# A change to a kernel

A Trainium2 kernel in raw Bass. Each change is traced through the code before it is run; then its result is given, and at the end why.

## The kernel

This version passes the check below. Parts that the changes do not touch are left out, as marked.

~~~python
import math
from contextlib import ExitStack
import concourse.bass as bass
from concourse import mybir
P = 128
F32 = mybir.dt.float32
I32 = mybir.dt.int32
U32 = mybir.dt.uint32
ALU = mybir.AluOpType
ACT = mybir.ActivationFunctionType
AX = mybir.AxisListType
EPS = 1e-5
GT = 4
# ... lines 14 to 60 stand in the diff
    NT = src.shape[1]
    NG = NT // GT
    DK = D // P
    NE, _, H = w1.shape
    HK = H // P
    R = D + 2
    NJ_ALL = (2 * NP + NE * (P - 1)) // P
    CAP = NP + P
# ... lines 69 to 78 stand in the diff
        return nc.values_load_multi_w_load_instructions(row, engines=[engine], min_val=0, max_val=most, **check)[1]
    unchecked = {"skip_runtime_bounds_check_because": "worked out on the chip from node numbers, within these bounds"}
    with ExitStack() as ctx:
        def sb(name, shape, dt=F32):
            return ctx.enter_context(nc.sbuf_tensor(name, shape, dt))
        def sem(name):
            return ctx.enter_context(nc.semaphore(name))
        bank = [ctx.enter_context(nc.psum_tensor(f"bank{i}", [P, 512], F32)) for i in range(8)]
        turned_b, hidden_b, result_b, sums_b, product_b, small_b = bank[2:8]
# ... lines 88 to 91 left out
        w1_of = [heap[:, behind + s * DK * H:behind + (s + 1) * DK * H].rearrange("p (k h) -> p k h", k=DK) for s in range(XW)]
        behind += XW * DK * H
        hid = [heap[:, behind + s * H:behind + (s + 1) * H].rearrange("p (k t) -> p k t", k=HK) for s in range(2)]
        assert behind + 2 * H <= NB * D
        agg = sb("agg", [P, NB + 1, D + 1])
        ring = sb("ring", [P, GS * GT, D + 1])
        onehot = sb("onehot", [P, GS, GT, P])
# ... lines 99 to 103 left out
        wr_sb = sb("wr_sb", [P, DK, NE])
        br_sb = sb("br_sb", [P, NE])
# ... lines 106 to 122 left out
        inside = sb("inside", [P, NT])
# ... lines 124 to 127 left out
        block_i = sb("block_i", [1, NG], I32)
# ... lines 129 to 141 left out
        rows = [sb(f"rows{s}", [P, 2, R]) for s in range(XP)]
        slot_i = [sb(f"slot_i{s}", [P, 2], I32) for s in range(XP)]
        sums_t = [sb(f"sums_t{s}", [P, 2 * DK, P]) for s in range(2)]
        normal_t = [sb(f"normal_t{s}", [P, DK, P]) for s in range(2)]
# ... lines 146 to 149 left out
        logits = [sb(f"logits{s}", [P, NE]) for s in range(2)]
# ... lines 151 to 169 left out
        list_f = sb("list_f", [1, 2, NJ_ALL])
        list_i = sb("list_i", [1, NJ_ALL, 2], I32)
        end_i = sb("end_i", [1, NE], I32)
        spread = [sb(f"spread{c}", [P, NE]) for c in range(2)]
# ... lines 174 to 180 stand in the diff
        var_ready, root_ready, stats_ready, feat_ready = (sem(n) for n in ("var_ready", "root_ready", "stats_ready", "feat_ready"))
        table_out = sem("table_out")
        trash_out = sem("trash_out")
        base_ready, base_bc, miss_sum, miss_bc, miss_ready = (
            sem(n) for n in ("base_ready", "base_bc", "miss_sum", "miss_bc", "miss_ready"))
        chain = sem("chain")
        gathered = [sem(f"gathered{q}") for q in range(GS)]
        hot_ready, summed, added = (sem(n) for n in ("hot_ready", "summed", "added"))
# ... lines 189 to 191 left out
        class Pass:
            def __init__(self, name, planned):
                self.planned = planned
                def one(n):
                    return sem(f"{name}_{n}")
                def ring_of(n, depth):
                    return [sem(f"{name}_{n}{s}") for s in range(depth if planned else 1)]
                self.sums_set = one("sums_set")
                self.sums_turned = one("sums_turned")
                self.sums_copied = one("sums_copied")
                self.produced = one("produced")
                self.x1_set = one("x1_set")
                self.moments = one("moments")
                self.root = one("root")
                self.normal = one("normal")
                self.second = one("second")
                self.normal_turned = one("normal_turned")
                self.normal_copied = one("normal_copied")
# ... lines 210 to 214 left out
                self.acc_set = one("acc_set")
# ... lines 216 to 221 left out
                self.hidden = one("hidden")
                self.biased = one("biased")
                self.gelu = one("gelu")
                self.result = one("result")
# ... lines 226 to 230 left out
                self.c_choose = one("c_choose")
                self.c_place = one("c_place")
                self.c_list = one("c_list")
# ... lines 234 to 236 left out
                self.scattered = ring_of("scattered", XP)
                self.row_in = ring_of("row_in", XR)
                self.w1_in = ring_of("w1_in", XW)
            def slot(self, n, depth):
                return n % depth if self.planned else 0
            def use(self, n, depth):
                return n // depth + 1 if self.planned else n + 1
            def freed(self, n, depth):
                return max(n - depth + 1, 0) if self.planned else n
        main, again = Pass("p", True), Pass("r", False)
        d_hidden, d_biased, d_gelu, d_result, d_sum, d_share, d_out = (
            sem(n) for n in ("d_hidden", "d_biased", "d_gelu", "d_result", "d_sum", "d_share", "d_out"))
        LAST = NB - 1
# ... lines 250 to 261 stand in the diff
        @block.sync
        def _(sp):
            def hold(s, v):
                if isinstance(v, int) and v == 0:
                    return
                sp.wait_ge(s, v)
                if not isinstance(v, int):
                    sp.sem_inc(gate_sp, 1)
# ... lines 270 to 282 left out
            sp.dma_start(wr_sb[:, :, :], w_r.rearrange("(k p) n -> p k n", p=P)).then_inc(small_in, 16)
            sp.dma_start(br_sb[:, :], b_r.broadcast_to([P, NE])).then_inc(small_in, 16)
# ... lines 285 to 288 left out
            sp.dma_start(rows_tab[NE * CAP:NE * CAP + P, :], empty_row[:, :]).then_inc(trash_out, 16)
            sp.wait_ge(table_out, 16 * LC_N)
            def load_nodes(S, n, b):
                s = S.slot(n, XF)
                hold(S.normal, S.freed(n, XF))
# ... lines 294 to 296 left out
            def store_x1(S, n, b):
                s = S.slot(n, XF)
                hold(S.x1_set, n + 1)
                sp.dma_start(nodes(out, b), xf[s][:, :]).then_inc(S.x1_out[s], 16)
            def all_placed(S, n):
                if S.planned:
                    for m in range(max(n - XP + 1, 0), n + 1):
                        sp.wait_ge(S.scattered[m % XP], 32 * (m // XP + 1))
                else:
                    sp.wait_ge(S.scattered[0], 32 * (n + 1))
            def close_lists(S, n_lists):
                sp.wait_ge(S.listed, n_lists)
                for e0 in range(0, NE, 4):
                    ends = load_values(mybir.EngineType.SP, end_i[0:1, e0:e0 + 4], NE * CAP - P, **unchecked)
                    for end in ends:
                        sp.dma_start(rows_tab[bass.ds(end, P), :], empty_row[:, :]).then_inc(S.ends_out, 16)
                sp.wait_ge(S.ends_out, 16 * NE)
            def load_w1(e):
                w = (NJ + e) % XW
                hold(main.hidden, min(NJ + e - XW + 1, NJ))
# ... lines 317 to 329 stand in the diff
            for k in range(HK):
                sp.dma_start(w2_sb[:, k, :, :], w2[:, k * P:(k + 1) * P, :].rearrange("e p d -> p e d")).then_inc(w2_in, 16)
            sp.dma_start(b1_sb[:, :, :], b1).then_inc(b_in, 16)
# ... lines 333 to 344 stand in the diff
                        if c == len(lists) - 1:
# ... lines 346 to 352 stand in the diff
            sp.dma_start(nodes(out, 0), xf[LAST % XF][:, :]).then_inc(d_out, 16)
            sp.wait_ge(trash_out, 32)
            sp.wait_ge(d_out, 16)
            n_miss = sp.value_load(missed_i[0:1, 0:1], min_val=0, max_val=2 * NT * P)
            with sp.If(n_miss > 0):
                sp.wait_ge(edges_done, 1)
                load_nodes(again, 0, 0)
                store_x1(again, 0, 0)
                with sp.Fori(1, NB) as n:
                    load_nodes(again, n, n)
# ... lines 363 to 371 stand in the diff
                if isinstance(v, int) and v == 0:
                    return
                pool.wait_ge(s, v)
                if not isinstance(v, int):
                    pool.sem_inc(gate_pool, 1)
# ... lines 377 to 381 left out
            pool.iota(caps[:, :], [[CAP, NE + 1]], base=0, channel_multiplier=0, **precise).then_inc(consts, 1)
# ... lines 383 to 401 left out
            def gather(t):
                g, q = NG - 1 - t, t % GS
                if t >= GS:
                    pool.wait_ge(summed, t - GS + 1)
                for i in range(GT):
                    k = g * GT + i
                    pool.indirect_dma_start(ring[:, q * GT + i, 0:D], None, table,
                                            bass.IndirectOffsetOnAxis(src_sb[:, k:k + 1], 0)).then_inc(gathered[q], 16)
            def scatter_rows(S, n):
                s = S.slot(n, XP)
                hold(S.second, n + 1)
                hold(S.rows_set, n + 1)
                for c in range(2):
                    pool.indirect_dma_start(rows_tab, bass.IndirectOffsetOnAxis(slot_i[s][:, c:c + 1], 0),
                                            rows[s][:, c, :], None).then_inc(S.scattered[s], 16)
            def x1_stored(S, n):
                if S.planned:
# ... lines 419 to 422 left out
            def add_rows(S, j):
                hold(S.y_added, 16 * j)
                hold(S.y_set, j + 1)
                pool.indirect_dma_start(out, bass.IndirectOffsetOnAxis(row[S.slot(j, XR)][:, D + 1:R].bitcast(I32), 0),
                                        y_out[S.slot(j, XY)][:, :], None, compute_op=ALU.add).then_inc(S.y_added, 16)
            pool.wait_ge(src_in, 16)
            pool.wait_ge(table_out, 16 * LC_N)
            pool.wait_ge(ring_ones, 1)
            seen = -1
# ... lines 432 to 441 stand in the diff
                        pool.wait_ge(trash_out, 32)
                    add_rows(main, j)
            pool.wait_ge(main.y_added, 16 * NJ)
            n_miss = pool.value_load(missed_i[0:1, 0:1], min_val=0, max_val=2 * NT * P)
            with pool.If(n_miss > 0):
                with pool.Fori(0, NT) as t:
                    pool.wait_ge(m_sum, NB * t + 1)
                    pool.tensor_copy(idx[:, 0:1], src_sb[:, bass.ds(t, 1)]).then_inc(m_idx, 1)
                    pool.wait_ge(m_idx, t + 1)
                    pool.sem_inc(gate_pool, 1)
                    pool.indirect_dma_start(ring[:, 0, 0:D], None, table,
                                            bass.IndirectOffsetOnAxis(idx[:, 0:1], 0)).then_inc(m_gathered, 16)
                scatter_rows(again, 0)
                with pool.Fori(1, NB) as n:
                    scatter_rows(again, n)
# ... lines 457 to 462 left out
        def _(act):
            def hold(s, v):
                if isinstance(v, int) and v == 0:
                    return
                act.wait_ge(s, v)
                if not isinstance(v, int):
                    act.sem_inc(gate_act, 1)
# ... lines 470 to 474 left out
            for c in range(LC_N):
                lo, hi = first_of[c], first_of[c + 1]
                act.wait_ge(stats_ready, c + 1)
                for b in range(lo, hi):
                    act.activation(xs[:, b, :], xs[:, b, :], ACT.Identity, bias=nmr[:, b:b + 1],
# ... lines 480 to 483 left out
            def copy_sums(S, n):
                hold(S.produced, S.freed(n, 2))
                hold(S.sums_turned, n + 1)
                act.copy(sums_t[S.slot(n, 2)][:, :, :], sums_b[:, :].rearrange("p (k t) -> p k t", k=2 * DK)).then_inc(S.sums_copied, 1)
            def root(S, n):
                s = S.slot(n, 2)
                hold(S.moments, n + 1)
                act.activation(nscale[s][:, :], nmv[s][:, 1:2], ACT.Sqrt, bias=eps_2[:, 0:1], scale=1.0 + EPS).then_inc(S.root, 1)
            def second_row(S, n):
                s = S.slot(n, XP)
                hold(S.normal, n + 1)
                act.copy(rows[s][:, 1, 0:D], rows[s][:, 0, 0:D]).then_inc(S.second, 1)
            def copy_normal(S, n):
                hold(S.routed, S.freed(n, 2))
                hold(S.normal_turned, n + 1)
# ... lines 499 to 505 stand in the diff
                s = S.slot(n, 2)
                hold(S.lead_set, n + 1)
                act.activation(share[s][:, :], lead[s][:, :], ACT.Tanh, scale=0.5).then_inc(S.shared, 1)
            def copy_row(S, j):
                s = S.slot(j, 2)
                hold(S.hidden, S.freed(j, 2))
                hold(S.row_turned, j + 1)
                for k in range(DK):
                    last = act.activation(row_t[s][:, k, :], turned_b[:, k * P:(k + 1) * P], ACT.Identity,
                                          bias=gb_sb[:, 1, k:k + 1], scale=gb_sb[:, 0, k:k + 1])
                last.then_inc(S.row_copied, 1)
            def gelu(S, j):
                s = S.slot(j, 2)
                hold(S.biased, j + 1)
                act.activation(hid[s], hid[s], ACT.Gelu).then_inc(S.gelu, 1)
            def dense_gelu(e):
# ... lines 522 to 542 stand in the diff
                act.wait_ge(edges_done, 1)
                def finish_again(n):
                    copy_sums(again, n)
                    root(again, n)
                    second_row(again, n)
                    copy_normal(again, n)
                    shares(again, n)
                def tile_again(j):
                    copy_row(again, j)
                    gelu(again, j)
# ... lines 553 to 559 left out
        def _(pe):
            def hold(s, v):
                if isinstance(v, int) and v == 0:
                    return
                pe.wait_ge(s, v)
                if not isinstance(v, int):
                    pe.sem_inc(gate_pe, 1)
# ... lines 567 to 569 left out
            pe.matmul(product_b[:, 0:NG], ones[0:1, :], base_f, start=True, stop=True).then_inc(base_bc, 1)
            pe.wait_ge(miss_sum, 1)
            pe.matmul(small_b[0:1, 0:1], n_missed[:, 0:1], ones[:, 0:1], start=True, stop=True).then_inc(miss_bc, 1)
            pe.wait_ge(ring_ones, 1)
            def turn(to, rows_of):
                for k in range(DK):
                    last = pe.transpose(to[:, k * P:(k + 1) * P], rows_of[:, k * P:(k + 1) * P], ident[:, :])
                return last
            def group(t):
                q = t % GS
                pe.wait_ge(hot_ready, t + 1)
                pe.wait_ge(gathered[q], 16 * GT * (t // GS + 1))
                if t >= 2:
                    pe.wait_ge(added, t - 1)
                for i in range(GT):
# ... lines 585 to 596 stand in the diff
                    turn(sums_b[:, 0:D], sums_again)
                turn(sums_b[:, D:2 * D], ff[s]).then_inc(S.sums_turned, 1)
            def product(S, n):
# ... lines 600 to 605 stand in the diff
                    pe.matmul(product_b[:, D:2 * D], t[:, k, :], wn_sb[:, k, :], start=(k == 0), stop=(k == DK - 1))
                for k in range(DK):
                    pe.matmul(product_b[:, 0:D], t[:, DK + k, :], ws_sb[:, k, :], start=(k == 0), stop=False)
# ... lines 609 to 632 stand in the diff
                hold(S.row_copied, S.freed(j, 1))
                turn(turned_b, row[S.slot(j, XR)]).then_inc(S.row_turned, 1)
            def hidden(S, j):
                w = S.slot(j, XW)
                hold(S.row_copied, j + 1)
                hold(S.w1_in[w], 16 * DK * S.use(j, XW))
                hold(S.biased, S.freed(j, 1))
                for c in range(HK):
                    for k in range(DK):
                        last = pe.matmul(hidden_b[:, c * P:(c + 1) * P], w1_of[w][:, k, c * P:(c + 1) * P],
                                         row_t[S.slot(j, 2)][:, k, :], start=(k == 0), stop=(k == DK - 1))
                last.then_inc(S.hidden, 1)
            def results(S, j):
                s = S.slot(j, 2)
                hold(S.gelu, j + 1)
                hold(S.c_y, S.freed(j, 1))
                e, = load_values(mybir.EngineType.PE, list_i[0:1, bass.ds(j, 1), 0], NE - 1, **unchecked)
                for k in range(HK):
                    last = pe.matmul(result_b[:, 0:D], hid[s][:, k, :],
                                     w2_sb[:, k, bass.ds(e, 1), :].rearrange("p o d -> p (o d)"), start=(k == 0), stop=(k == HK - 1))
                last.then_inc(S.result, 1)
            dense_hidden_b, dense_result_b = (hidden_b, bank[0]), (result_b, bank[1])
            def dense_hidden(e):
                w = (NJ + e) % XW
                if e == 0:
                    pe.wait_ge(main.normal_copied, NB)
                    pe.wait_ge(main.biased, NJ)
                pe.wait_ge(main.w1_in[w], 16 * DK * ((NJ + e) // XW + 1))
                if e >= 2:
                    pe.wait_ge(d_biased, e - 1)
                for c in range(HK):
                    for k in range(DK):
                        last = pe.matmul(dense_hidden_b[e % 2][:, c * P:(c + 1) * P], w1_of[w][:, k, c * P:(c + 1) * P],
                                         normal_t[LAST % 2][:, k, :], start=(k == 0), stop=(k == DK - 1))
                last.then_inc(d_hidden, 1)
            def dense_result(e):
                pe.wait_ge(d_gelu, e + 1)
                if e == 0:
                    pe.wait_ge(main.c_y, NJ)
                if e >= 2:
                    pe.wait_ge(d_sum, 2 * (e - 1))
                for k in range(HK):
                    last = pe.matmul(dense_result_b[e % 2][:, 0:D], hid[e % 2][:, k, :], w2_sb[:, k, e, :],
# ... lines 676 to 705 stand in the diff
            pe.wait_ge(miss_ready, 1)
            n_miss = pe.value_load(missed_i[0:1, 0:1], min_val=0, max_val=2 * NT * P)
            with pe.If(n_miss > 0):
                with pe.Fori(0, NT) as t:
                    pe.wait_ge(m_gathered, 16 * (t + 1))
# ... lines 711 to 717 left out
                def finish_again(n):
                    turn_sums(again, n, n)
                    product(again, n)
                    turn_normal(again, n)
                    router(again, n)
                    place(again, n)
                def tile_again(j):
                    turn_row(again, j)
                    hidden(again, j)
# ... lines 727 to 730 left out
                count(again, 0, NB - 1)
# ... lines 732 to 736 left out
        def _(dve):
            def hold(s, v):
                if isinstance(v, int) and v == 0:
                    return
                dve.wait_ge(s, v)
                if not isinstance(v, int):
                    dve.sem_inc(gate_dve, 1)
# ... lines 744 to 748 left out
            def linker(s, first, count):
                done = [0]
                def after(ins):
                    done[0] += 1
                    assert done[0] <= count
                    ins.then_inc(s, 1)
                    hold(s, first + done[0])
# ... lines 756 to 759 left out
            def moments_of(c):
                lo, hi = first_of[c], first_of[c + 1]
                dve.wait_ge(x_in[c], 16)
                for b in range(lo, hi):
                    last = dve.bn_stats(stats[:, b, :], xs[:, b, :])
                link(last)
                for b in range(lo, hi):
                    last = dve.bn_aggr(mv[:, b, :], stats[:, b, :])
# ... lines 768 to 798 left out
            link(dve.tensor_tensor(down[:, 1:NG], base_i[0:1, 1:NG], base_i[0:1, 0:NG - 1], ALU.is_lt))
            link(dve.tensor_reduce(fine[:, 0:1], down, AX.X, ALU.add))
            link(dve.tensor_tensor(n_missed[0:1, 0:1], n_missed[0:1, 0:1], fine[:, 0:1], ALU.add))
            link(dve.tensor_scalar(block_i[:, :], base_i[0:1, :], 7, None, ALU.arith_shift_right))
            for n in range(NB - 1):
                f, g = NB - 1 - n, NG - 1 - done_at[n]
                last = dve.tensor_copy(claim[:, f - 1:f], block_i[:, g:g + 1])
            link(last)
# ... lines 807 to 813 left out
            dve.tensor_copy(missed_i[:, :], small_b[0:1, 0:1]).then_inc(miss_ready, 1)
            dve.wait_ge(agg_zero, NB + 1)
            def one_hots(t):
                g, q = NG - 1 - t, t % GS
                if t >= GS:
                    dve.wait_ge(summed, t - GS + 1)
# ... lines 820 to 822 left out
            def add_sums(t, blk):
                g = NG - 1 - t
                dve.wait_ge(summed, t + 1)
                if t:
                    dve.wait_ge(added, t)
                for n, mask in ((0, in_first), (1, in_second)):
                    a = agg[:, bass.ds(blk + n, 1), :].rearrange("p o d -> p (o d)")
                    last = dve.scalar_tensor_tensor(out=a, in0=bank[t % 2][:, 0:D + 1], scalar=mask[:, g:g + 1],
                                                    in1=a, op0=ALU.mult, op1=ALU.add)
                last.then_inc(added, 1)
            def degrees(S, n, b):
# ... lines 834 to 840 stand in the diff
                after(dve.reciprocal(ninv[s][:, :], ninv[s][:, :]))
            def x1_sums(S, n):
                s, s2 = S.slot(n, XF), S.slot(n, 2)
                after = linker(S.c_sum, 2 * n, 2)
                hold(S.produced, n + 1)
                after(dve.scalar_tensor_tensor(out=xf[s][:, :], in0=product_b[:, D:2 * D], scalar=ninv[s2][:, 0:1], in1=xf[s][:, :],
                                               op0=ALU.mult, op1=ALU.add))
                dve.tensor_tensor(xf[s][:, :], xf[s][:, :], product_b[:, 0:D], ALU.add).then_inc(S.x1_set, 1)
                hold(S.x1_set, n + 1)
                after(dve.bn_stats(nstats[s2][:, :], xf[s][:, :]))
                dve.bn_aggr(nmv[s2][:, :], nstats[s2][:, :]).then_inc(S.moments, 1)
            def normal(S, n):
                s, s2, p = S.slot(n, XF), S.slot(n, 2), S.slot(n, XP)
                after = linker(S.c_scale, n, 1)
                hold(S.root, n + 1)
                after(dve.reciprocal(nscale[s2][:, :], nscale[s2][:, :]))
                hold(S.scattered[p], 32 * (S.use(n, XP) - 1))
                dve.tensor_scalar(rows[p][:, 0, 0:D], xf[s][:, :], nmv[s2][:, 0:1], nscale[s2][:, 0:1],
                                  ALU.subtract, ALU.mult).then_inc(S.normal, 1)
            def choose(S, n):
                s = S.slot(n, 2)
                after = linker(S.c_choose, 5 * n, 5)
# ... lines 863 to 869 stand in the diff
                after(dve.tensor_copy(top_f[s][:, :], top_i[s][:, 0:2]))
                after(dve.tensor_tensor(choice[s][:, :, :], iota[:, 0:NE].unsqueeze(1).broadcast_to([P, 2, NE]),
                                        top_f[s][:, :].unsqueeze(2).broadcast_to([P, 2, NE]), ALU.is_equal))
                dve.tensor_tensor(both[s][:, :], choice[s][:, 0, :], choice[s][:, 1, :], ALU.add).then_inc(S.chosen, 1)
            def slots(S, n, b):
                s, s2 = S.slot(n, XP), S.slot(n, 2)
                after = linker(S.c_place, 3 * n, 3)
                hold(S.placed, n + 1)
                after(dve.tensor_tensor(places[:, :], small_b[:, D + 16:D + 16 + NE], caps[:, 0:NE], ALU.add))
                after(dve.tensor_tensor(chosen_place[:, :, :], choice[s2][:, :, :],
                                        places[:, :].unsqueeze(1).broadcast_to([P, 2, NE]), ALU.mult))
                dve.tensor_tensor(placed_so_far[:, :], placed_so_far[:, :], both[s2][:, :], ALU.add).then_inc(S.acc_set, 1)
                after(dve.tensor_reduce(slot_f[:, :], chosen_place[:, :, :], AX.X, ALU.add))
                dve.tensor_copy(slot_i[s][:, :], slot_f[:, :])
                dve.tensor_copy(rows[s][:, :, D + 1].bitcast(I32), node_i[:, bass.ds(b, 1)].broadcast_to([P, 2]))
                hold(S.shared, n + 1)
                dve.scalar_tensor_tensor(out=rows[s][:, :, D], in0=signs[:, :], scalar=share[s2][:, 0:1], in1=half[:, :],
                                         op0=ALU.mult, op1=ALU.add).then_inc(S.rows_set, 1)
            def hand_out(S, c, first, upto_n, whole):
                k = upto_n - first
                after = linker(S.c_list, 12 * c, 12)
                dve.wait_ge(S.counted, c + 1)
                counts = small_b[0:1, D + 32:D + 32 + NE]
                if whole:
                    dve.tensor_tensor(end_i[:, :], counts, caps[0:1, 0:NE], ALU.add)
                    after(dve.tensor_scalar(full_i[:, :], counts, float(P - 1), None, ALU.add))
                else:
                    after(dve.tensor_copy(full_i[:, :], counts))
                after(dve.tensor_scalar(full_i[:, :], full_i[:, :], 7, None, ALU.arith_shift_right))
                after(dve.tensor_tensor(fresh[:, :], full_i[:, :], handed[:, :], ALU.subtract))
                after(dve.tensor_tensor_scan(upto[:, 1:], ones[0:1, 0:NE], fresh[:, :], 0.0, ALU.mult, ALU.add))
                after(dve.tensor_scalar(upto[:, 1:], upto[:, 1:], float(k), None, ALU.min))
                after(dve.tensor_tensor(fresh[:, :], handed[:, :], upto[:, 0:NE], ALU.subtract))
                dve.tensor_tensor(handed[:, :], fresh[:, :], upto[:, 1:], ALU.add)
                dve.tensor_copy(tile_0[:, NE:], caps[0:1, NE:])
                after(dve.scalar_tensor_tensor(out=tile_0[:, 0:NE], in0=fresh[:, :], scalar=float(P), in1=caps[0:1, 0:NE],
# ... lines 906 to 915 left out
                dve.tensor_scalar(list_i[:, first:upto_n, 1], list_f[:, 1, 0:k], float(NE * CAP), None, ALU.min).then_inc(S.listed, 1)
# ... lines 917 to 924 left out
            def weighted(S, j, e):
                y = y_out[S.slot(j, XY)]
                after = linker(S.c_y, j, 1)
                hold(S.y_added, 16 * S.freed(j, XY))
                hold(S.result, j + 1)
                after(dve.tensor_tensor(y[:, :], result_b[:, 0:D], b2_sb[:, bass.ds(e, 1), :].rearrange("p o d -> p (o d)"),
                                        ALU.add))
                dve.tensor_scalar(y[:, :], y[:, :], row[S.slot(j, XR)][:, D:D + 1], None, ALU.mult).then_inc(S.y_set, 1)
            dense_hidden_b, dense_result_b = (hidden_b, bank[0]), (result_b, bank[1])
            def dense_shares():
                s = LAST % 2
                dve.wait_ge(main.chosen, NB)
                dve.wait_ge(main.shared, NB)
                after = linker(d_share, 0, 3)
                after(dve.scalar_tensor_tensor(out=two_shares[:, :], in0=signs[:, :], scalar=share[s][:, 0:1], in1=half[:, :],
                                               op0=ALU.mult, op1=ALU.add))
                after(dve.tensor_scalar(spread[0][:, :], choice[s][:, 0, :], two_shares[:, 0:1], None, ALU.mult))
                after(dve.scalar_tensor_tensor(out=spread[1][:, :], in0=choice[s][:, 1, :], scalar=two_shares[:, 1:2],
                                               in1=spread[0][:, :], op0=ALU.mult, op1=ALU.add))
            def dense_bias(e):
                if e == 0:
                    dve.wait_ge(main.result, NJ)
# ... lines 947 to 951 left out
            def dense_sum(e):
                y = xf[LAST % XF][:, :]
# ... lines 954 to 957 left out
                dve.wait_ge(d_sum, 2 * e + 1)
                dve.wait_ge(d_result, e + 1)
                dve.scalar_tensor_tensor(out=y, in0=dense_result_b[e % 2][:, 0:D], scalar=spread[1][:, e:e + 1], in1=y,
# ... lines 961 to 989 stand in the diff
                    if e == 0:
# ... lines 991 to 1003 stand in the diff
                dve.wait_ge(main.y_added, 16 * NJ)
                with dve.Fori(0, NT) as t:
                    with dve.Fori(0, NB) as w:
                        dve.wait_ge(m_sum, NB * t + w + 1)
                        dve.tensor_scalar(onehot[:, 0, 0, :], iota[:, :], missed[:, bass.ds(t, 1)], None,
                                          ALU.is_equal).then_inc(m_hot, 1)
                        dve.wait_ge(m_hot, NB * t + w + 1)
                        m = missed[:, bass.ds(t, 1)]
                        dve.tensor_scalar(m, m, float(-P), None, ALU.add)
                        dve.wait_ge(m_sum, NB * t + w + 2)
                        a = agg[:, bass.ds(w, 1), :].rearrange("p o d -> p (o d)")
# ... lines 1015 to 1019 left out
                def finish_again(n):
                    degrees(again, n, n)
                    x1_sums(again, n)
                    normal(again, n)
                    choose(again, n)
                    slots(again, n, n)
# ... lines 1026 to 1069 left out
~~~

## The check

Each version is built for the chip and then run in the instruction-level simulator with its race detector on. The run must end, and the outputs must be finite and agree with the reference within bounds. A version can fail by a data race, a semaphore race, a deadlock, NaN or inf, wrong values, a read of memory that it has not written, or a refusal by the build. The simulator fills memory that was never written with NaN and refuses most reads of bytes that still belong to an earlier tile.

## Change 1, to the kernel above

~~~diff
--- before.py
+++ after.py
@@ -14,47 +14,61 @@
 GS = 4
 LC = 7
 CHUNKS = (3, *[LC] * 6, 4)
-AHEAD = 4
+AHEAD = 5
 XF = 3
-XP = 5
-XR = 9
+XP = 6
+XR = 10
 XW = 3
 XY = 6
-SCATTER_AT = 11
-ADD_AT = 8
-LATE_SCATTER_AT = 7
-LATE_ADD_AT = 5
 CONSTS = 17
 FIRST_LIST = 4
 LIST_STEP = 4
 FINISH_GAP = 3.45
 TILE_GAP = 1.75
+BLOCK_STEPS = {"turn": (0, 0), "copy": (1, 0), "product": (2, 1), "x1": (3, 1), "root": (3, 1), "normal": (4, 2),
+               "store": (4, 2), "second": (5, 2), "turn_normal": (5, 3), "copy_normal": (6, 3), "router": (7, 4),
+               "choose": (8, 4), "shares": (8, 4), "place": (9, 5), "slots": (10, 5), "count": (11, 6), "list": (12, 6),
+               "scatter": (13, 7)}
+TILE_STEPS = {"turn": (0, 0), "copy": (1, 0), "hidden": (2, 1), "bias": (3, 1), "gelu": (3, 1), "result": (4, 2),
+              "weigh": (5, 2), "add": (9, 5)}
 def plan(NB, NG, NE):
     done_at = []
     for n in range(NB - 1):
         g = int((NG * GT * P * math.sqrt((NB - 1 - n) / NB) - 1024) // (GT * P))
         done_at.append(NG - 1 - max(g, 0))
     done_at.append(NG - 1)
-    finish, scatter = [], []
+    late = NB - 4
+    first = []
     for n in range(NB - 1):
-        finish.append(max(done_at[n] + 1, AHEAD + math.ceil(FINISH_GAP * n), finish[-1] + 3 if finish else 0))
-        scatter.append(finish[n] + (SCATTER_AT if n < NB - 4 else LATE_SCATTER_AT))
-    finish.append(NG)
+        first.append(max(done_at[n] + 2, AHEAD + math.ceil(FINISH_GAP * n), first[-1] + 3 if first else 0))
+    first.append(NG)
+    block_at = {}
+    for step, at in BLOCK_STEPS.items():
+        block_at[step] = []
+        for n in range(NB):
+            slot = first[n] + at[n >= late]
+            block_at[step].append(max(slot, block_at[step][-1] + 1) if n >= late else slot)
     lists = []
     for n in [*range(FIRST_LIST, NB - 3, LIST_STEP), NB - 3]:
         lists.append((n, 2 * (n + 1) - (NE - 1)))
     lists.append((NB - 2, 2 * (NB - 1) + NE * (P - 1) // P))
-    begin, add, list_of = [], [], []
+    begin, tight, list_of = [], [], []
     at = 0.0
     for c, (n, upto) in enumerate(lists):
-        ready = scatter[n] + 2
-        late = c >= len(lists) - 3
+        ready = max(block_at["scatter"][n], block_at["list"][n]) + 2
         for j in range(len(begin), upto):
-            at = max(at + (1.0 if late else TILE_GAP), ready)
+            tight.append(c >= len(lists) - 3)
+            at = max(at + (1.0 if tight[-1] else TILE_GAP), ready)
             begin.append(math.ceil(at))
-            add.append(max(begin[-1] + (LATE_ADD_AT if late else ADD_AT), add[-1] if add else 0))
             list_of.append(c)
-    return done_at, finish, scatter, lists, begin, add, list_of
+    tile_at = {}
+    for step, off in TILE_STEPS.items():
+        tile_at[step] = []
+        at = 0.0
+        for j in range(len(begin)):
+            at = max(begin[j] + off[tight[j]], at + 0.6)
+            tile_at[step].append(math.ceil(at))
+    return done_at, block_at, lists, tile_at, list_of
 def build(nc, x, src, dst, w_self, w_neigh, b_gnn, gamma, beta, w_r, b_r, w1, b1, w2, b2, out):
     NP, D = x.shape
     NB = NP // P
@@ -69,10 +83,10 @@
     first_of = [sum(CHUNKS[:c]) for c in range(len(CHUNKS) + 1)]
     LC_N = len(CHUNKS)
     assert first_of[-1] == NB and NG % GS == 0 and NJ_ALL <= P and DK == 2 and NE == 8
-    done_at, finish, scatter, lists, begin, add, list_of = plan(NB, NG, NE)
-    NJ = len(begin)
-    DENSE = NG + 4
-    END = max(add[-1] + 1, DENSE + NE + 1)
+    done_at, block_at, lists, tile_at, list_of = plan(NB, NG, NE)
+    NJ = len(list_of)
+    DENSE = block_at["router"][NB - 1]
+    END = max(tile_at["add"][-1] + 1, DENSE + NE + 1)
     table = nc.dram_tensor("feature_table", [NP, D], F32, kind="Internal").ap()
     rows_tab = nc.dram_tensor("expert_rows", [NE * CAP + P, R], F32, kind="Internal").ap()
     def load_values(engine, row, most, **check):
@@ -174,7 +188,8 @@
         two_shares = sb("two_shares", [P, 2])
         row = [sb(f"row{s}", [P, R]) for s in range(XR)]
         row_t = [sb(f"row_t{s}", [P, DK, P]) for s in range(2)]
-        y_out = [sb(f"y_out{s}", [P, D]) for s in range(XY)]
+        in_scratch = NT // D
+        y_out = [inside[:, s * D:(s + 1) * D] for s in range(in_scratch)] + [sb(f"y_out{s}", [P, D]) for s in range(in_scratch, XY)]
         small_in, dst_in, src_in, w2_in, b_in = (sem(n) for n in ("small_in", "dst_in", "src_in", "w2_in", "b_in"))
         x_in = [sem(f"x_in{c}") for c in range(LC_N)]
         consts, agg_zero, ring_ones = (sem(n) for n in ("consts", "agg_zero", "ring_ones"))
@@ -250,12 +265,12 @@
         block = ctx.enter_context(nc.Block())
         def nodes(t, b):
             return t[bass.ds(b * P, P), :]
-        def in_slot(t):
-            return [j for j in range(NJ) if begin[j] == t]
-        def stage_in(t, k):
-            return [n for n in range(NB) if finish[n] + k == t]
-        def routed_in(t, k):
-            return [n for n in stage_in(t, k) if n < LAST]
+        def blocks_in(t, step, ahead=0):
+            return [n for n in range(NB) if block_at[step][n] - ahead == t]
+        def routed_in(t, step):
+            return [n for n in blocks_in(t, step) if n < LAST]
+        def tiles_in(t, step, ahead=0):
+            return [j for j in range(NJ) if tile_at[step][j] - ahead == t]
         def dense_in(t):
             return [e for e in range(NE) if DENSE + e == t]
         list_at = {n: c for c, (n, upto_n) in enumerate(lists)}
@@ -317,13 +332,15 @@
                 hold(d_hidden, max(e - XW + 1, 0))
                 for k in range(DK):
                     sp.dma_start(w1_of[w][:, k, :], w1[e, k * P:(k + 1) * P, :]).then_inc(main.w1_in[w], 16)
-            def load_tile(S, j):
-                s, w = S.slot(j, XR), S.slot(j, XW)
+            def load_rows(S, j):
+                s = S.slot(j, XR)
                 hold(S.y_added, 16 * S.freed(j, XR))
+                at, = load_values(mybir.EngineType.SP, list_i[0:1, bass.ds(j, 1), 1], NE * CAP, **unchecked)
+                sp.dma_start(row[s][:, :], rows_tab[bass.ds(at, P), :]).then_inc(S.row_in[s], 16)
+            def load_w1_of(S, j):
+                w = S.slot(j, XW)
                 hold(S.hidden, S.freed(j, XW))
                 e, = load_values(mybir.EngineType.SP, list_i[0:1, bass.ds(j, 1), 0], NE - 1, **unchecked)
-                at, = load_values(mybir.EngineType.SP, list_i[0:1, bass.ds(j, 1), 1], NE * CAP, **unchecked)
-                sp.dma_start(row[s][:, :], rows_tab[bass.ds(at, P), :]).then_inc(S.row_in[s], 16)
                 for k in range(DK):
                     sp.dma_start(w1_of[w][:, k, :], w1[bass.ds(e, 1), k * P:(k + 1) * P, :].rearrange("o p h -> p (o h)")).then_inc(S.w1_in[w], 16)
             load_nodes(main, 0, NB - 1)
@@ -333,12 +350,14 @@
             sp.dma_start(b2_sb[:, :, :], b2.broadcast_to([P, NE * D]).rearrange("p (e d) -> p e d", e=NE)).then_inc(b_in, 16)
             seen = -1
             for t in range(END):
-                for n in routed_in(t, 2):
+                for n in routed_in(t, "store"):
                     store_x1(main, n, NB - 1 - n)
-                for n in stage_in(t, -2):
+                for n in blocks_in(t, "turn", 2):
                     if n:
                         load_nodes(main, n, NB - 1 - n)
-                for j in in_slot(t + 2):
+                for j in tiles_in(t, "hidden", 2):
+                    load_w1_of(main, j)
+                for j in tiles_in(t, "turn", 2):
                     c = list_of[j]
                     if c > seen:
                         all_placed(main, lists[c][0])
@@ -346,7 +365,7 @@
                             close_lists(main, c + 1)
                         sp.wait_ge(main.listed, c + 1)
                         seen = c
-                    load_tile(main, j)
+                    load_rows(main, j)
             for e in range(NE):
                 load_w1(e)
             sp.wait_ge(d_sum, 2 * NE)
@@ -363,9 +382,11 @@
                     store_x1(again, n, n)
                 all_placed(again, NB - 1)
                 close_lists(again, 1)
-                load_tile(again, 0)
+                load_rows(again, 0)
+                load_w1_of(again, 0)
                 with sp.Fori(1, NJ_ALL) as j:
-                    load_tile(again, j)
+                    load_rows(again, j)
+                    load_w1_of(again, j)
         @block.gpsimd
         def _(pool):
             def hold(s, v):
@@ -432,10 +453,9 @@
             for t in range(END):
                 if t < NG:
                     gather(t)
-                for n in range(LAST):
-                    if scatter[n] == t:
-                        scatter_rows(main, n)
-                for j in [j for j in range(NJ) if add[j] == t]:
+                for n in routed_in(t, "scatter"):
+                    scatter_rows(main, n)
+                for j in tiles_in(t, "add"):
                     if list_of[j] > seen:
                         seen = list_of[j]
                         x1_stored(main, lists[seen][0])
@@ -499,7 +519,7 @@
                 if S.planned and n == 0:
                     act.wait_ge(small_in, 16 * 7)
                 for k in range(DK):
-                    last = act.activation(normal_t[S.slot(n, 2)][:, k, :], small_b[:, k * P:(k + 1) * P], ACT.Identity,
+                    last = act.activation(normal_t[S.slot(n, 2)][:, k, :], sums_b[:, k * P:(k + 1) * P], ACT.Identity,
                                           bias=gb_sb[:, 1, k:k + 1], scale=gb_sb[:, 0, k:k + 1])
                 last.then_inc(S.normal_copied, 1)
             def shares(S, n):
@@ -522,21 +542,21 @@
                 act.wait_ge(d_biased, e + 1)
                 act.activation(hid[e % 2], hid[e % 2], ACT.Gelu).then_inc(d_gelu, 1)
             for t in range(END):
-                for j in in_slot(t):
+                for j in tiles_in(t, "copy"):
                     copy_row(main, j)
-                for j in in_slot(t - 1):
+                for j in tiles_in(t, "gelu"):
                     gelu(main, j)
-                for n in stage_in(t, 3):
+                for n in blocks_in(t, "copy_normal"):
                     copy_normal(main, n)
-                for n in stage_in(t, 4):
+                for n in blocks_in(t, "shares"):
                     shares(main, n)
                 for e in dense_in(t):
                     dense_gelu(e)
-                for n in stage_in(t, 1):
+                for n in blocks_in(t, "root"):
                     root(main, n)
-                for n in routed_in(t, 2):
+                for n in routed_in(t, "second"):
                     second_row(main, n)
-                for n in stage_in(t, 0):
+                for n in blocks_in(t, "copy"):
                     copy_sums(main, n)
             n_miss = act.value_load(missed_i[0:1, 0:1], min_val=0, max_val=2 * NT * P)
             with act.If(n_miss > 0):
@@ -585,12 +605,15 @@
                     last = pe.matmul(bank[t % 2][:, 0:D + 1], onehot[:, q, i, :], ring[:, q * GT + i, :],
                                      start=(i == 0), stop=(i == GT - 1))
                 last.then_inc(summed, 1)
+            issued = {"sums": 0, "normal": 0, "product": 0, "router": 0, "count": 0}
             def turn_sums(S, n, b):
                 s = S.slot(n, XF)
+                hold(S.normal_copied, issued["normal"] if S.planned else n)
+                issued["sums"] += 1
                 hold(S.node_in[s], 32 * S.use(n, XF))
                 hold(S.sums_copied, S.freed(n, 1))
                 if S.planned:
-                    pe.wait_ge(added, finish[n])
+                    pe.wait_ge(added, done_at[n] + 1)
                     turn(sums_b[:, 0:D], agg[:, b, 0:D])
                 else:
                     hold(S.sums_set, n + 1)
@@ -600,6 +623,8 @@
                 t = sums_t[S.slot(n, 2)]
                 hold(S.sums_copied, n + 1)
                 hold(S.x1_set, S.freed(n, 1))
+                hold(S.c_choose, max(5 * issued["router"] - 4, 0) if S.planned else 5 * n)
+                issued["product"] += 1
                 if S.planned and n == 0:
                     pe.wait_ge(small_in, 16 * 7)
                 for k in range(DK):
@@ -609,24 +634,29 @@
                 pe.matmul(product_b[:, 0:D], ones[0:1, :], bg_sb[:, :], start=False, stop=True).then_inc(S.produced, 1)
             def turn_normal(S, n):
                 hold(S.normal, n + 1)
-                hold(S.acc_set, S.freed(n, 1))
-                if S.planned and n - 1 in list_at:
-                    pe.wait_ge(S.c_list, 12 * list_at[n - 1] + 1)
-                turn(small_b, rows[S.slot(n, XP)][:, 0, :]).then_inc(S.normal_turned, 1)
+                hold(S.sums_copied, issued["sums"] if S.planned else n + 1)
+                issued["normal"] += 1
+                turn(sums_b, rows[S.slot(n, XP)][:, 0, :]).then_inc(S.normal_turned, 1)
             def router(S, n):
                 hold(S.normal_copied, n + 1)
+                hold(S.x1_set, issued["product"] if S.planned else n + 1)
+                issued["router"] += 1
                 for k in range(DK):
-                    last = pe.matmul(small_b[:, D:D + NE], normal_t[S.slot(n, 2)][:, k, :], wr_sb[:, k, :],
+                    last = pe.matmul(product_b[:, 0:NE], normal_t[S.slot(n, 2)][:, k, :], wr_sb[:, k, :],
                                      start=(k == 0), stop=(k == DK - 1))
                 last.then_inc(S.routed, 1)
             def place(S, n):
                 hold(S.chosen, n + 1)
+                hold(S.acc_set, S.freed(n, 1))
+                if S.planned:
+                    hold(S.c_list, max(12 * issued["count"] - 11, 0))
                 pe.matmul(small_b[:, D + 16:D + 16 + NE], upper[:, :], both[S.slot(n, 2)][:, :], start=True, stop=False)
                 pe.matmul(small_b[:, D + 16:D + 16 + NE], ones[:, :], placed_so_far[:, :], start=False, stop=True).then_inc(S.placed, 1)
             def count(S, c, n):
                 pe.wait_ge(S.acc_set, n + 1)
                 if c:
                     pe.wait_ge(S.listed, c)
+                issued["count"] += 1
                 pe.matmul(small_b[0:1, D + 32:D + 32 + NE], ones[:, 0:1], placed_so_far[:, :], start=True, stop=True).then_inc(S.counted, 1)
             def turn_row(S, j):
                 hold(S.row_in[S.slot(j, XR)], 16 * S.use(j, XR))
@@ -676,30 +706,30 @@
                                      start=(k == 0), stop=(k == HK - 1))
                 last.then_inc(d_result, 1)
             for t in range(END):
-                for j in in_slot(t):
+                for j in tiles_in(t, "turn"):
                     turn_row(main, j)
-                for j in in_slot(t - 1):
+                for j in tiles_in(t, "hidden"):
                     hidden(main, j)
-                for n in stage_in(t, 6):
+                for n in blocks_in(t, "count"):
                     if n in list_at:
                         count(main, list_at[n], n)
-                for n in routed_in(t, 5):
+                for n in routed_in(t, "place"):
                     place(main, n)
-                for n in stage_in(t, 4):
+                for n in blocks_in(t, "router"):
                     router(main, n)
                 for e in dense_in(t):
                     dense_hidden(e)
                 for e in dense_in(t - 1):
                     dense_result(e)
-                for n in stage_in(t, 3):
+                for n in blocks_in(t, "turn_normal"):
                     turn_normal(main, n)
-                for n in stage_in(t, 1):
+                for n in blocks_in(t, "product"):
                     product(main, n)
-                for j in in_slot(t - 2):
+                for j in tiles_in(t, "result"):
                     if j == 0:
                         pe.wait_ge(w2_in, 16 * HK)
                     results(main, j)
-                for n in stage_in(t, 0):
+                for n in blocks_in(t, "turn"):
                     turn_sums(main, n, NB - 1 - n)
                 if t < NG:
                     group(t)
@@ -834,7 +864,7 @@
                 s = S.slot(n, 2)
                 after = linker(S.c_degree, 2 * n, 2)
                 if S.planned:
-                    dve.wait_ge(added, min(finish[n] + 1, NG))
+                    dve.wait_ge(added, done_at[n] + 1)
                 else:
                     dve.tensor_copy(sums_again, agg[:, bass.ds(b, 1), 0:D].rearrange("p o d -> p (o d)")).then_inc(S.sums_set, 1)
                 after(dve.tensor_scalar(ninv[s][:, :], agg[:, bass.ds(b, 1), D], 1.0, None, ALU.max))
@@ -863,7 +893,7 @@
                 hold(S.routed, n + 1)
                 if S.planned and n == 0:
                     dve.wait_ge(small_in, 16 * 7)
-                after(dve.tensor_tensor(logits[s][:, :], small_b[:, D:D + NE], br_sb[:, :], ALU.add))
+                after(dve.tensor_tensor(logits[s][:, :], product_b[:, 0:NE], br_sb[:, :], ALU.add))
                 after(dve.max(top[s][:, :], logits[s][:, :]))
                 dve.tensor_tensor(lead[s][:, :], top[s][:, 0:1], top[s][:, 1:2], ALU.subtract).then_inc(S.lead_set, 1)
                 after(dve.max_index(top_i[s][:, :], top[s][:, :], logits[s][:, :]))
@@ -961,29 +991,31 @@
                                          op0=ALU.mult, op1=ALU.add).then_inc(d_sum, 1)
             one_hots(0)
             one_hots(1)
-            of_tile = {}
+            of_tile, window_of = {}, {}
             for t in range(END):
                 if t < NG:
                     if t % GS == 0:
                         g = NG - 1 - t
-                        blocks = load_values(mybir.EngineType.DVE, block_i[0:1, g - GS + 1:g + 1], NB - 1, **unchecked)
+                        windows = load_values(mybir.EngineType.DVE, block_i[0:1, g - GS + 1:g + 1], NB - 1, **unchecked)
+                        for i in range(GS):
+                            window_of[t + i] = windows[GS - 1 - i]
                     if t + 2 < NG:
                         one_hots(t + 2)
-                for n in stage_in(t, 2):
+                for n in blocks_in(t, "normal"):
                     normal(main, n)
-                for j in in_slot(t - 1):
+                for j in tiles_in(t, "bias"):
                     if j == 0:
                         dve.wait_ge(b_in, 32)
                     dve.wait_ge(main.listed, list_of[j] + 1)
                     of_tile[j] = expert(j)
                     hidden_bias(main, j, of_tile[j])
-                for n in stage_in(t, 6):
+                for n in blocks_in(t, "list"):
                     if n in list_at:
                         c = list_at[n]
                         hand_out(main, c, lists[c - 1][1] if c else 0, lists[c][1], c == len(lists) - 1)
-                for n in routed_in(t, 5):
+                for n in routed_in(t, "slots"):
                     slots(main, n, NB - 1 - n)
-                for n in stage_in(t, 4):
+                for n in blocks_in(t, "choose"):
                     choose(main, n)
                 for e in dense_in(t):
                     dense_bias(e)
@@ -991,13 +1023,13 @@
                         dense_shares()
                 for e in dense_in(t - 1):
                     dense_sum(e)
-                for n in stage_in(t, 1):
+                for n in blocks_in(t, "x1"):
                     x1_sums(main, n)
-                for j in in_slot(t - 2):
+                for j in tiles_in(t, "weigh"):
                     weighted(main, j, of_tile.pop(j))
-                if t < NG:
-                    add_sums(t, blocks[GS - 1 - t % GS])
-                for n in stage_in(t, 0):
+                if 1 <= t <= NG:
+                    add_sums(t - 1, window_of.pop(t - 1))
+                for n in blocks_in(t, "turn"):
                     degrees(main, n, NB - 1 - n)
             n_miss = dve.value_load(missed_i[0:1, 0:1], min_val=0, max_val=2 * NT * P)
             with dve.If(n_miss > 0):
~~~

### Trace

1. Inventory, in diff order.
- Constants: AHEAD 5, XP 6, XR 10. `plan` now gives a slot per step, with separate early and late offsets.
- DENSE and END come from the new tables.
- `y_out` partly views `inside`.
- `blocks_in`, `routed_in` and `tiles_in` replace `stage_in` and `in_slot`.
- SP splits `load_tile` into `load_rows` and `load_w1_of`. Pool takes its slots from the tables.
- ACT's `copy_normal` reads `sums_b` instead of `small_b`, and the ACT loop uses the tables.
- PE: the `issued` counters are new. `turn_normal` writes `sums_b`, and `router` writes `product_b[:, 0:NE]`. The holds change on `normal_copied`, `sums_copied`, `x1_set`, `c_choose`, `acc_set`, `c_list`. The loop uses the tables.
- DVE: `degrees` waits on `done_at[n] + 1`, `choose` reads `product_b`, and `add_sums` runs one slot later through `window_of`.

2. Sizes. `CHUNKS` sums to 3 + 42 + 4 = 49, so NB = 49, LAST = 48, late = 45. `DK == 2` gives D = 256. NG is not printed. `FINISH_GAP * 48` is 166, so a workable NG lies a little above that; sixteen edges per node would give NT = 784 and NG = 196. That value is used below, and its effect is bounded in step 8.

3. Space. `rows` grows by 2 × 258 × 4 = 2064 bytes and `row` by 1032. With NT = 784, `in_scratch` is 3 and `y_out` gives back 3072. The net of these three is +24 bytes. The total cannot be formed from the printed lines. The lines that write and read `inside` are left out; the first `y_out` write by DVE comes long after the mask set-up.

4. Do two users of `sums_b` collide? `turn_sums` holds `hold(S.normal_copied, issued["normal"] ...)` before it writes, and `turn_normal` holds `hold(S.sums_copied, issued["sums"] ...)`. ACT's `copy_normal` increments `normal_copied` on its last activation, which is after its reads. Each overwrite therefore follows the read of the old contents. The bank is ordered, and PE matmuls complete in program order.

5. Does the delayed `add_sums` starve anyone? In slot t DVE does group t-1. PE's `group(t)` needs added ≥ t-1, meaning group t-2, added in slot t-1. `one_hots(t+2)` needs summed ≥ t-1. The first block turns no earlier than `done_at[n] + 2`. For LAST, `first` = NG, and `add_sums(NG-1)` runs in slot NG before `degrees(48)`. `window_of[t-1]` was filled before its pop. This part advances.

6. `product_b` now has two users, so the waits run both ways. `router` holds `hold(S.x1_set, issued["product"])`. `product` holds `hold(S.c_choose, max(5 * issued["router"] - 4, 0))`, which is the first link of `choose` for the newest router issued. The accesses are ordered; the question is whether each counterpart is placed early enough in DVE's stream. A middle trip: early offsets put router at +7, choose at +8, product at +2, x1 at +3. If router(n) and product(m) share slot t, choose(n) and x1(m) share DVE's slot t+1, and the DVE loop runs `choose` before `x1`. That closes for early blocks. For late blocks product and x1 are both +1 and router and choose are both +4, so everything is in slot t, again choose first. It closes only if choose really stays in router's slot.

7. The transition from early to late is worked by hand. `first[n]` is `AHEAD + ceil(3.45 n)` where that dominates:
- n = 44: 5 + ceil(151.8) = 157. n = 45: 5 + ceil(155.25) = 161. n = 46: 5 + ceil(158.7) = 164.
- For NG = 196, `done_at[46]` has g = int(196 × 0.2020 − 2) = 37, giving 158, so 160 < 164. The gap term binds; `done_at[44]` and `done_at[45]` are lower still.

Late slots use `max(slot, block_at[step][-1] + 1)`:
- router[44] = 164, so router[45] = max(165, 165) = 165.
- choose[44] = 165, so choose[45] = max(165, 166) = 166.
- product[45] = 162, so product[46] = 165.
- x1[45] = max(162, 161) = 162, so x1[46] = 165.

The clamp moved choose(45) one slot later without moving router(45).

PE in slot 165: `router(main, 45)` raises `issued["router"]` to 46. Then `product(main, 46)` holds c_choose ≥ 5 × 46 − 4 = 226.

DVE: choose has five `after` links per block (logits, max, max_index, top_f, choice). After choose(44) in slot 165, c_choose is 225. The 226th increment is the logits add of choose(45), issued in slot 166. Before that, in slot 165, `x1_sums(main, 46)` does `hold(S.produced, n + 1)`, which is produced ≥ 47. That increment sits on the last matmul of product(46), behind PE's wait for 226.

PE thus waits for DVE's slot 166 while DVE waits in slot 165 for PE. Both streams are in order and no other engine increments `c_choose` or `produced`. The cycle does not depend on timing.

8. How far does this rest on NG? It needs f44, f45, f46 spaced 4 and 3, which holds while `done_at[46] + 2` is at most 164, that is NG up to about 200. It is independent of list and tile timing. A larger NG would give other spacings and could miss this coincidence. The earlier `first[-1] + 3` chain stays below the 3.45 line, so it does not shift these numbers.

9. Remaining places. `place` holds `acc_set` and the first `c_list` link of each issued count, which protects `small_b` and `placed_so_far`. Block n-6 is about 20 slots older than block n, whose `normal` reuses its rows slot, against an offset of 13 − 4 from `normal` to `scatter`. Tile `hidden` precedes `bias` in PE and DVE order even where tight offsets share a slot. `load_w1_of` follows the `listed` wait, because `turn` of a tile precedes `hidden` by two slots; when tight the gap is one slot, still later. Values such as `of_tile` live one slot longer, and the register supply is not printed.

10. Weighing. Step 7's cycle is certain on every schedule at the inferred NG, and it is met in slot 165, before any output can be compared. No race or illegal operand was found ahead of it. The only slack is the unprinted NG. Forecast: the kernel stalls, with PE at product(46) and DVE at x1_sums(46).

Verdict before the run: it deadlocks (chance of passing: 10 in 100).

### Result

The version failed with a data race.

~~~text
RaceCondition: Single-core race (core 0)
READ(agg) without proper synchronization with prior op WRITE(agg) which is DVE instruction #2046, but this READ is only synchronized with DVE instructions through #2043.
Prior Instruction I-24058 : DVE TensorScalarPtr out=[dt.float32@agg_set:R[DVE_tmp_24056][[12850, 128], [1, 257]]] in=[dt.float32@bank1_set:[[512, 128], [1, 257]], dt.float32@in_second_set+32:[[196, 128], [1, 1]], dt.float32@agg_set:R[DVE_tmp_24056][[12850, 128], [1, 257]]] op0=AluOpType.mult reverse0=False op1=AluOpType.add reverse1=False apply_transpose=False is_tensor_scalar_addr=False is_scalar_tensor_tensor=True is_tensor_tensor_scan=False negate_second_output=False  update:S[added]++1
Current Instruction I-24060 : DVE TensorScalarPtr wait:S[added]>=159 out=[dt.float32@ninv0_set:[[1, 128], [1, 1]]] in=[dt.float32@agg_set+770:[[12850, 128], [257, 1]], 1] op0=AluOpType.max reverse0=False op1=AluOpType.bypass reverse1=False apply_transpose=False is_tensor_scalar_addr=False is_scalar_tensor_tensor=False is_tensor_tensor_scan=False negate_second_output=False  update:S[p_c_degree]++1
~~~

## Trying a fix

`degrees(46)` reads block 2 of `agg` after added >= 159, `done_at[46] + 1`. Mask column 32 of 196 makes the prior write group 163, issued just before it in slot 164; its window's second half rewrites block 2. The edited `wait_ge(added, ...)` lines in `degrees` and `turn_sums` are the fault. Both must count every group issued: `block_at["turn"][n]`. Behind it stand step 7's cycle and, from the same compressed tables, `place(45)` (167) ahead of `count(44)` (168); late blocks starting at 47 need no clamp. `hidden(77)` (177) waits for bias 76 (178), so tiles need one slot each. DENSE 200 precedes the last tile. Consecutive `turn_normal` or `router` calls with nothing between also overwrite unread banks; each needs its predecessor's read.

~~~diff
--- before.py
+++ after.py
@@ -38,5 +38,5 @@
         done_at.append(NG - 1 - max(g, 0))
     done_at.append(NG - 1)
-    late = NB - 4
+    late = NB - 2
     first = []
     for n in range(NB - 1):
@@ -67,5 +67,5 @@
         at = 0.0
         for j in range(len(begin)):
-            at = max(begin[j] + off[tight[j]], at + 0.6)
+            at = max(begin[j] + off[tight[j]], at + 1.0)
             tile_at[step].append(math.ceil(at))
     return done_at, block_at, lists, tile_at, list_of
@@ -86,5 +86,5 @@
     done_at, block_at, lists, tile_at, list_of = plan(NB, NG, NE)
     NJ = len(list_of)
-    DENSE = block_at["router"][NB - 1]
+    DENSE = max(block_at["router"][NB - 1], tile_at["weigh"][-1])
     END = max(tile_at["add"][-1] + 1, DENSE + NE + 1)
     table = nc.dram_tensor("feature_table", [NP, D], F32, kind="Internal").ap()
@@ -614,5 +614,5 @@
                 hold(S.sums_copied, S.freed(n, 1))
                 if S.planned:
-                    pe.wait_ge(added, done_at[n] + 1)
+                    pe.wait_ge(added, block_at["turn"][n])
                     turn(sums_b[:, 0:D], agg[:, b, 0:D])
                 else:
@@ -636,4 +636,6 @@
                 hold(S.normal, n + 1)
                 hold(S.sums_copied, issued["sums"] if S.planned else n + 1)
+                if S.planned:
+                    hold(S.normal_copied, n)
                 issued["normal"] += 1
                 turn(sums_b, rows[S.slot(n, XP)][:, 0, :]).then_inc(S.normal_turned, 1)
@@ -641,4 +643,6 @@
                 hold(S.normal_copied, n + 1)
                 hold(S.x1_set, issued["product"] if S.planned else n + 1)
+                if S.planned:
+                    hold(S.c_choose, max(5 * n - 4, 0))
                 issued["router"] += 1
                 for k in range(DK):
@@ -865,5 +869,5 @@
                 after = linker(S.c_degree, 2 * n, 2)
                 if S.planned:
-                    dve.wait_ge(added, done_at[n] + 1)
+                    dve.wait_ge(added, block_at["turn"][n])
                 else:
                     dve.tensor_copy(sums_again, agg[:, bass.ds(b, 1), 0:D].rearrange("p o d -> p (o d)")).then_inc(S.sums_set, 1)
~~~

In slot `block_at["turn"][n]` DVE has issued exactly that many groups, and PE's next group follows the turn, so neither read meets a write. Block 47 turns in slot 171, far enough behind block 46 for every late step to follow its predecessor. The dense part now starts at 206, after the last weighing. The remaining risk is the aliased `y_out` and the left-out holds, since no run has yet passed slot 164. Chance of passing: 72 in 100.

The patched version passed the check.

The pass confirms the patch as a whole in simulation; it was not run on a chip. The new `added` waits cure the race; no run tested the other hunks alone. The patch gives up the tight late offsets of blocks 45 and 46, the tiles' 0.6 spacing and the dense start in slot 200. The forecast's "after the last weighing" is false: in slot 206 `dense_bias(0)` comes before `weighted` of tile 102. Its claim that consecutive `turn_normal` calls overwrite an unread bank does not hold for these tables: a `turn_sums` stands between them, except before `turn_normal(45)` of the unpatched version and `turn_normal(46)` of the patched one, and there `router(44)`, issued earlier in the same slot, and `router(45)`, issued one slot earlier, already wait for `copy_normal(44)` and `copy_normal(45)`. The added hold in `turn_normal` is therefore redundant here.

## Why change 1 failed

A wait on `added` orders a read only after the adds that it counts. A block that has received its last edge can still be rewritten as the second block of a later window, so completion of its sums is no bound. The rule comes from the message, and the Trainium skill's VectorE page agrees: program order on that engine does not make a read after a write safe.

The earlier `degrees` waited for `min(finish[n] + 1, NG)`, which covered the add just issued. On PE, `finish[n]` left out one add only, and that add needed `group(finish[n])`, issued after the turn.

No run showed a second fault.

Chip harm is unclear. The missing order is real, but if the mask is zero for that block, the write puts back equal values. The mask's construction is left out.

The trace in hindsight. Step 5 went wrong. It traced `add_sums` and `degrees` only for progress and ended "This part advances", never comparing the changed wait with the newest add. Step 7 already had `done_at[46]` = 158 and first = 164: wait 159, adds issued through group 163. At g = 32 the planner's curve gives 49·(32/196)² ≈ 1.3, so the window is likely 1, whose second write goes to block 2. Step 10 therefore weighed the cycle without the race that stands ahead of it, and its verdict of a deadlock is wrong.

Step 7's cycle recounts correctly, but it lies one slot after the reported race and was never run. The NG = 196 that step 2 inferred is confirmed by the message. In the patched version block 45 keeps the early offsets: its router moves to 168, after product(46) in 166.

Steps 4 and 6 paired each bank's two users but not one user with itself. For `sums_b` the order holds all the same: `turn_normal(45)` in 164 has no wait of its own for `copy_normal(44)`, but `router(44)`, ahead of it in that slot, has one. For `product_b`, step 6's "The accesses are ordered" is false: `router(45)` in 165 waits for no `choose(44)`, in DVE's 165, and no `product` stands between `router(44)` and `router(45)`. Step 9 took the `place` holds as enough, though place(45) in 167 precedes count(44) in 168, and it closed the hidden and bias order of tiles without working the early-to-late transition.

To carry over. When an accumulate moves to another slot or a reader's wait is retargeted from schedule slot to expected completion, compare the wait value with the newest write issued before the reader, including same-engine writes and the second block of a window.
